# Saving the old node features to DRAM on the sync queue behind the RGCN pair pass (`RgcnBehind.keep` and its `kept` semaphore)

A Trainium2 kernel in raw Bass, reviewed for correctness before it was run.

## The reference

~~~python
import numpy as np
import jax
import jax.numpy as jnp
def _softmax(x, axis=-1):
    return jax.nn.softmax(x, axis=axis)
def _gelu(x):
    return jax.nn.gelu(x, approximate=True)
def _silu(x):
    return jax.nn.silu(x)
def _sigmoid(x):
    return jax.nn.sigmoid(x)
def _layernorm(x, axis=-1, eps=1e-05):
    m = jnp.mean(x, axis=axis, keepdims=True)
    v = jnp.var(x, axis=axis, keepdims=True)
    return (x - m) / jnp.sqrt(v + eps)
def _scatter_add(tgt, idx, src, axis=0):
    return tgt.at[idx].add(src)
def _segment_sum(src, seg, n):
    return jax.ops.segment_sum(src, seg, n)
kernel_name = 'mk_gnn_preln_d4_gnn_r16_8276aa'
def setup_inputs(seed: int=0):
    np.random.seed(seed)
    _w = jnp.asarray
    def _rec_inputs():
        import jax
        import jax.numpy as jnp
        _gk = jax.random.key(seed)
        x = -0.0003713 + 1 * jax.random.normal(jax.random.fold_in(_gk, 1), (6250, 256), jnp.float32)
        src = jax.random.randint(jax.random.fold_in(_gk, 2), (100000,), 0, 6250, jnp.int32)
        dst = jnp.minimum((6250 * jax.random.uniform(jax.random.fold_in(_gk, 3), (100000,)) ** 2.0).astype(jnp.int32), 99999)
        _o = jnp.argsort(dst, stable=True)
        src = src[_o]
        dst = dst[_o]
        edge_attr_3 = -0.000451519 + 1.00018 * jax.random.normal(jax.random.fold_in(_gk, 12), (100000, 3), jnp.float32)
        edge_type_8 = jax.random.randint(jax.random.fold_in(_gk, 14), (100000,), 0, 8, jnp.int32)
        return (x, src, dst, edge_attr_3, edge_type_8)
    x, src, dst, edge_attr_3, edge_type_8 = _rec_inputs()
    def _L0_gnn_setup():
        import jax, jax.numpy as jnp
        import numpy as np
        N_NODES = 3125
        N_EDGES = 50000
        key = jax.random.key(seed)
        k = jax.random.split(key, 7)
        in_feat, inter_dim, out_feat = (256, 256, 256)
        h = jax.random.normal(k[0], (N_NODES, in_feat), dtype=jnp.float32)
        w = jax.random.normal(k[1], (N_EDGES, 3), dtype=jnp.float32)
        edge_src = jax.random.randint(k[2], (N_EDGES,), 0, N_NODES, dtype=jnp.int32)
        edge_dst = jax.random.randint(k[3], (N_EDGES,), 0, N_NODES, dtype=jnp.int32)
        W1 = jax.random.normal(k[4], (inter_dim, in_feat + 3), dtype=jnp.float32) * jnp.sqrt(2.0 / (in_feat + 3 + inter_dim))
        b1 = jnp.zeros((inter_dim,), dtype=jnp.float32)
        W2 = jax.random.normal(k[5], (out_feat, in_feat + inter_dim), dtype=jnp.float32) * jnp.sqrt(2.0 / (in_feat + inter_dim + out_feat))
        return {'h': h, 'w': w, 'edge_src': edge_src, 'edge_dst': edge_dst, 'W1': W1, 'b1': b1, 'W2': W2}
    _L0_gnn_all = _L0_gnn_setup()
    _L0_gnn_in = {k: v for k, v in _L0_gnn_all.items() if k in ('W1', 'b1', 'W2')}
    del _L0_gnn_all
    def _L1_gnn_setup():
        import jax, jax.numpy as jnp
        import numpy as np
        N_NODES = 3125
        N_EDGES = 50000
        D_IN = 256
        D_OUT = 256
        N_REL = 8
        key = jax.random.key(seed)
        k_x, k_ei, k_et, k_w = jax.random.split(key, 4)
        x = jax.random.normal(k_x, (N_NODES, D_IN), dtype=jnp.float32)
        edge_index = jax.random.randint(k_ei, (2, N_EDGES), 0, N_NODES, dtype=jnp.int32)
        edge_type = jax.random.randint(k_et, (N_EDGES,), 0, N_REL, dtype=jnp.int32)
        limit = float(np.sqrt(6.0 / (D_IN + D_OUT)))
        weight = jax.random.uniform(k_w, (N_REL, D_IN, D_OUT), dtype=jnp.float32, minval=-limit, maxval=limit)
        bias = jnp.zeros((D_OUT,), dtype=jnp.float32)
        return {'x': x, 'edge_index': edge_index, 'edge_type': edge_type, 'weight': weight, 'bias': bias}
    _L1_gnn_all = _L1_gnn_setup()
    _L1_gnn_in = {k: v for k, v in _L1_gnn_all.items() if k in ('weight', 'bias')}
    del _L1_gnn_all
    def _L2_gnn_setup():
        import jax, jax.numpy as jnp
        import numpy as np
        N_NODES = 6250
        N_EDGES = 100000
        D_IN = 256
        HEADS = 8
        D_HEAD = 32
        NEG_SLOPE = 0.2
        BN_EPS = 1e-05
        key = jax.random.key(seed)
        ks = jax.random.split(key, 8)
        x = jax.random.normal(ks[0], (N_NODES, D_IN), dtype=jnp.float32)
        edge_index = jax.random.randint(ks[1], (2, N_EDGES), 0, N_NODES, dtype=jnp.int32)
        W = jax.random.normal(ks[2], (D_IN, HEADS * D_HEAD), dtype=jnp.float32) / np.sqrt(D_IN)
        att_src = jax.random.normal(ks[3], (HEADS, D_HEAD), dtype=jnp.float32) / np.sqrt(D_HEAD)
        att_dst = jax.random.normal(ks[4], (HEADS, D_HEAD), dtype=jnp.float32) / np.sqrt(D_HEAD)
        bias = jax.random.normal(ks[5], (HEADS * D_HEAD,), dtype=jnp.float32) * 0.01
        gamma = jnp.ones((HEADS * D_HEAD,), dtype=jnp.float32)
        beta = jnp.zeros((HEADS * D_HEAD,), dtype=jnp.float32)
        return {'x': x, 'edge_index': edge_index, 'W': W, 'att_src': att_src, 'att_dst': att_dst, 'bias': bias, 'gamma': gamma, 'beta': beta}
    _L2_gnn_all = _L2_gnn_setup()
    _L2_gnn_in = {k: v for k, v in _L2_gnn_all.items() if k in ('W', 'att_src', 'att_dst', 'bias', 'gamma', 'beta')}
    del _L2_gnn_all
    def _L3_gnn_setup():
        import jax, jax.numpy as jnp
        import numpy as np
        N_NODES = 6250
        N_EDGES = 200000
        D_FEAT = 256
        LEAKY_ALPHA = 0.2
        key = jax.random.key(seed)
        k1, k2, k3 = jax.random.split(key, 3)
        x = jax.random.normal(k1, (N_NODES, D_FEAT), dtype=jnp.float32)
        edge_index = jax.random.randint(k2, (2, N_EDGES), 0, N_NODES, dtype=jnp.int32)
        W = jax.random.normal(k3, (D_FEAT, D_FEAT), dtype=jnp.float32) * (1.0 / np.sqrt(D_FEAT))
        b = jnp.zeros((D_FEAT,), dtype=jnp.float32)
        return {'x': x, 'edge_index': edge_index, 'W': W, 'b': b}
    _L3_gnn_all = _L3_gnn_setup()
    _L3_gnn_in = {k: v for k, v in _L3_gnn_all.items() if k in ('W', 'b')}
    del _L3_gnn_all
    return {'x': x, 'src': src, 'dst': dst, 'edge_attr_3': edge_attr_3, 'edge_type_8': edge_type_8, 'L0_gnn_W1': _L0_gnn_in['W1'], 'L0_gnn_b1': _L0_gnn_in['b1'], 'L0_gnn_W2': _L0_gnn_in['W2'], 'L1_gnn_weight': _L1_gnn_in['weight'], 'L1_gnn_bias': _L1_gnn_in['bias'], 'L2_gnn_W': _L2_gnn_in['W'], 'L2_gnn_att_src': _L2_gnn_in['att_src'], 'L2_gnn_att_dst': _L2_gnn_in['att_dst'], 'L2_gnn_bias': _L2_gnn_in['bias'], 'L2_gnn_gamma': _L2_gnn_in['gamma'], 'L2_gnn_beta': _L2_gnn_in['beta'], 'L3_gnn_W': _L3_gnn_in['W'], 'L3_gnn_b': _L3_gnn_in['b']}
def reference(x, src, dst, edge_attr_3, edge_type_8, L0_gnn_W1, L0_gnn_b1, L0_gnn_W2, L1_gnn_weight, L1_gnn_bias, L2_gnn_W, L2_gnn_att_src, L2_gnn_att_dst, L2_gnn_bias, L2_gnn_gamma, L2_gnn_beta, L3_gnn_W, L3_gnn_b):
    import jax
    import jax.numpy as jnp
    def _L0_gnn_ref(h, w, edge_src, edge_dst, W1, b1, W2):
        import jax, jax.numpy as jnp
        import numpy as np
        N_NODES = 3125
        N_EDGES = 50000
        m = jnp.concatenate([h[edge_src], w], axis=1)
        tmp = jax.nn.relu(m @ W1.T + b1)
        h_N = jax.ops.segment_sum(tmp, edge_dst, num_segments=h.shape[0])
        h_total = jnp.concatenate([h, h_N], axis=1)
        h_lin = jax.nn.relu(h_total @ W2.T)
        norm = jnp.linalg.norm(h_lin, axis=-1, keepdims=True)
        return h_lin / jnp.maximum(norm, 1e-12)
    def _L1_gnn_ref(x, edge_index, edge_type, weight, bias):
        import jax, jax.numpy as jnp
        import numpy as np
        N_NODES = 3125
        N_EDGES = 50000
        D_IN = 256
        D_OUT = 256
        N_REL = 8
        num_nodes = x.shape[0]
        row, col = (edge_index[0], edge_index[1])
        xt = jnp.einsum('ni,rio->rno', x, weight)
        messages = xt[edge_type, col]
        out = jax.ops.segment_sum(messages, row, num_segments=num_nodes)
        return jax.nn.relu(out + bias)
    def _L2_gnn_ref(x, edge_index, W, att_src, att_dst, bias, gamma, beta):
        import jax, jax.numpy as jnp
        import numpy as np
        N_NODES = 6250
        N_EDGES = 100000
        D_IN = 256
        HEADS = 8
        D_HEAD = 32
        NEG_SLOPE = 0.2
        BN_EPS = 1e-05
        N = x.shape[0]
        H, D = att_src.shape
        xh = (x @ W).reshape(N, H, D)
        a_src = jnp.einsum('nhd,hd->nh', xh, att_src)
        a_dst = jnp.einsum('nhd,hd->nh', xh, att_dst)
        loops = jnp.arange(N, dtype=edge_index.dtype)
        src = jnp.concatenate([edge_index[0], loops])
        dst = jnp.concatenate([edge_index[1], loops])
        e = jax.nn.leaky_relu(a_src[src] + a_dst[dst], NEG_SLOPE)
        m = jax.ops.segment_max(e, dst, num_segments=N)
        e = jnp.exp(e - m[dst])
        denom = jax.ops.segment_sum(e, dst, num_segments=N)
        alpha = e / denom[dst]
        msg = xh[src] * alpha[:, :, None]
        out = jax.ops.segment_sum(msg, dst, num_segments=N).reshape(N, H * D) + bias
        mean = jnp.mean(out, axis=0)
        var = jnp.var(out, axis=0)
        out = (out - mean) * jax.lax.rsqrt(var + BN_EPS) * gamma + beta
        return out + x
    def _L3_gnn_ref(x, edge_index, W, b):
        import jax, jax.numpy as jnp
        import numpy as np
        N_NODES = 6250
        N_EDGES = 200000
        D_FEAT = 256
        LEAKY_ALPHA = 0.2
        N = x.shape[0]
        row = edge_index[0]
        col = edge_index[1]
        ones = jnp.ones(row.shape[0], dtype=x.dtype)
        deg = jax.ops.segment_sum(ones, row, num_segments=N)
        deg_safe = jnp.where(deg > 0, deg, 1.0)
        dinv_sqrt = jnp.where(deg > 0, jax.lax.rsqrt(deg_safe), 0.0)
        w = dinv_sqrt[row] * dinv_sqrt[col]
        h = jax.ops.segment_sum(w[:, None] * x[col], row, num_segments=N)
        h = h @ W + b
        return jnp.where(h >= 0, h, LEAKY_ALPHA * h)
    edge_index = jnp.stack([src, dst])
    h = jnp.maximum(_layernorm(x, axis=-1), 0.0)
    x = x + _L0_gnn_ref(h, edge_attr_3, src, dst, L0_gnn_W1, L0_gnn_b1, L0_gnn_W2)
    h = jnp.maximum(_layernorm(x, axis=-1), 0.0)
    x = x + _L1_gnn_ref(h, edge_index, edge_type_8, L1_gnn_weight, L1_gnn_bias)
    h = jnp.maximum(_layernorm(x, axis=-1), 0.0)
    x = x + _L2_gnn_ref(h, edge_index, L2_gnn_W, L2_gnn_att_src, L2_gnn_att_dst, L2_gnn_bias, L2_gnn_gamma, L2_gnn_beta)
    h = jnp.maximum(_layernorm(x, axis=-1), 0.0)
    x = x + _L3_gnn_ref(h, edge_index, L3_gnn_W, L3_gnn_b)
    return x
_drawn_inputs = setup_inputs
def setup_inputs(seed=0):
    import zlib
    import numpy as np
    out = dict(_drawn_inputs(seed))
    spreads = {'L0_gnn_b1': (0.0, 0.8),
     'L1_gnn_bias': (0.0, 0.304),
     'L2_gnn_gamma': (1.0, 0.2),
     'L2_gnn_beta': (0.0, 0.288),
     'L3_gnn_b': (0.0, 0.455)}
    factors = {'edge_attr_3': 8.0, 'L2_gnn_bias': 8.0}
    for name, (base, spread) in spreads.items():
        noise = np.random.default_rng([zlib.crc32(name.encode()), seed]).standard_normal(out[name].shape)
        drawn = base * np.exp(spread * noise) if base else spread * noise
        out[name] = jnp.asarray(drawn.astype(out[name].dtype))
    for name, factor in factors.items():
        out[name] = (out[name] * factor).astype(out[name].dtype)
    return out
~~~

## The kernel before

This version failed with a semaphore race:

~~~text
SemaphoreRace: DVE (I-19785) waits for semaphore $147 kept_behind_plain_0_src >= 16, which can be met by SP (I-15872) (incremented it to 16) and also by SP (I-15979) (incremented it to 80): on hardware the wait may pass after either.
~~~

Parts that the change does not touch are left out, as marked.

~~~python
from contextlib import ExitStack
import numpy as np
import concourse.bass as bass
from concourse import mybir
F32 = mybir.dt.float32
BF16 = mybir.dt.bfloat16
I32 = mybir.dt.int32
ALU = mybir.AluOpType
ACT = mybir.ActivationFunctionType
AX = mybir.AxisListType
P = 128
D = 256
HEADS, DH = 8, 32
NREL = 8
EPS = 1e-5
SLOPE = 0.2
CUTS = 0.102, 0.184, 0.327, 0.367, 0.388, 0.592
HEAD = 64
U = 16
REC = 8
PLACE = 7
AW = D + HEADS
XW = D + 2 * HEADS
BIG = 1e30
OWN = 7
SPAN = 60.0
LAG = {"edge_mlp": 9, "plain": 8, "attend": 13, "max": 5}
NODE_LAG = 4
PAIR_MODE = {"dst": "edge_mlp", "src": "plain"}
GOT_LAG = {"edge_mlp": 4, "plain": 0}
SHARE = {"edge_mlp": 2, "plain": 2}
AHEAD = 6
EARLY = {"edge_mlp": 12, "plain": 8}
NEED_LAG = {"edge_mlp": 2, "plain": 0}
AWAY = 131072.0
FIRST = 5
# ... lines 37 to 134 left out
def constants(nc, c, ctx):
    sh = c.sh
    sb = lambda name, shape, dt: ctx.enter_context(nc.sbuf_tensor(name, shape, dt))
# ... lines 138 to 150 left out
    with ExitStack() as st:
        sem = lambda name: nc.alloc_semaphore(name)
# ... lines 153 to 189 left out
class Edges:
    def __init__(self, nc, c, kind, ctx):
        sh = c.sh
        sb = lambda name, shape, dt=F32: ctx.enter_context(nc.sbuf_tensor(f"{name}_{kind}", shape, dt))
# ... lines 194 to 198 left out
def list_stage(nc, c, edges, other=None, first=0, end=0):
    sh = c.sh
    NB, ND, COLS, NT = sh.NB, sh.ND, sh.COLS, sh.NT
# ... lines 202 to 206 left out
    with ExitStack() as st:
        sb = lambda name, shape, dt=F32: st.enter_context(nc.sbuf_tensor(f"{name}_{kind}", shape, dt))
        sem = lambda name: nc.alloc_semaphore(f"{name}_{kind}")
# ... lines 210 to 223 left out
        psT = st.enter_context(nc.psum_tensor(f"psT_{kind}", [P, 1024], F32))
        ps = [st.enter_context(nc.psum_tensor(f"ps{k}_{kind}", [P, 512], F32)) for k in range(6)]
# ... lines 226 to 234 left out
        MANY = (P - 1) // 16 * 16
# ... lines 236 to 377 left out
def place_stage(nc, c, edges, first=0, end=0):
    sh = c.sh
    NB, COLS = sh.NB, sh.COLS
    kind = edges.kind
    kept = kind == "src"
    at = HEAD if kept else 0
    many = 1024 // HEAD
    lots = [(d, min(many, NB - d)) for d in range(0, NB, many)] if kept else []
    halves = [(p, min(p + 512, COLS)) for p in range(at, COLS, 512)]
    with ExitStack() as st:
        sb = lambda name, shape, dt=F32: st.enter_context(nc.sbuf_tensor(f"{name}_{kind}", shape, dt))
        sem = lambda name: nc.alloc_semaphore(f"{name}_{kind}")
        pos = sb("pos", [P, COLS])
        same = c.masks if kept else sb("own", [P, 4, COLS], BF16)
        psG = [st.enter_context(nc.psum_tensor(f"psG{k}_{kind}", [P, 1024], F32)) for k in range(4)]
        masked, ranked, raised, padded = sem("masked_here"), sem("ranked_here"), sem("raised"), sem("padded_here")
        placed, lotted, best_of = sem("placed_here"), sem("lotted"), sem("best_of")
        head_end = min(end, max(first, at // U)) if kept else end
        head, scatter = Scatter(nc, c, edges, first, head_end), Scatter(nc, c, edges, head_end, end)
        if kept:
            best, most = sb("best", [P, len(lots), HEAD]), sb("most", [P, HEAD])
            stats, moments = sb("stats", [P, 7, 6]), sb("moments", [P, 7, 2])
# ... lines 400 to 419 left out
        def _(dve):
# ... lines 421 to 423 left out
            for k, (d, n) in enumerate(lots):
                dve.wait_ge(lotted, k + 1)
                nc.vector.tensor_reduce(best[:, k, :], psG[k][:, 0:n * HEAD].rearrange("p (d n) -> p n d", n=HEAD),
                                        AX.X, ALU.max).then_inc(best_of, 1)
            if kept:
                dve.wait_ge(best_of, len(lots))
                nc.vector.tensor_reduce(most[:, :], best[:, :, :].rearrange("p k n -> p n k"), AX.X, ALU.max).then_inc(best_of, 1)
# ... lines 431 to 435 left out
            for n in range(NB + 2):
                if n < NB and not kept:
                    wait_count(dve, ranked, n - 3)
                    nc.vector.tensor_scalar(same[:, n % 4, :], edges.key[:, :], float(n), None, ALU.is_equal).then_inc(masked, 1)
# ... lines 440 to 447 left out
            place(at, COLS)
            if kept:
                ring = Ring(NB, 7)
                gate = Gate(dve, c.passed["dve"])
# ... lines 452 to 456 left out
        def _(pe):
# ... lines 458 to 464 left out
            for d in range(NB):
# ... lines 466 to 469 left out
                for a, z in halves:
                    nc.tensor.matmul(ps[:, a - at:z - at], c.digit_of[0:64 + NB, d:d + 1].to_broadcast([64 + NB, P]),
                                     edges.begins[0:64 + NB, a:z], start=True, stop=False, skip_group_check=True)
                if not kept:
                    pe.wait_ge(masked, d + 1)
                for a, z in halves:
                    last = nc.tensor.matmul(ps[:, a - at:z - at], c.rank_of[:, :], same[:, d if kept else d % 4, a:z],
                                            start=False, stop=True, skip_group_check=True)
                last.then_inc(ranked, 1)
        @block.scalar
        def _(act):
            if kept:
                norm_roots(nc, c, act, roots)
            else:
                act.wait_ge(placed, 1)
        @block.sync
        def _(sp):
            sp.wait_ge(placed, 2 if kept else 1)
class Scatter:
    def __init__(self, nc, c, edges, first, end):
        self.nc, self.edges, self.first, self.end = nc, edges, first, end
        self.gate = Gate(nc.gpsimd, c.passed["pool"])
        if end > first:
            self.left = [nc.alloc_semaphore(f"left{h}_{edges.kind}_from{first}") for h in range(2)]
# ... lines 494 to 516 left out
def edge_pass(nc, c, kind, table, width, index_word, mode, tag=""):
    sh = c.sh
    NT = sh.NT
# ... lines 520 to 525 left out
    with ExitStack() as st:
        sb = lambda name, shape, dt: st.enter_context(nc.sbuf_tensor(f"{name}_{nm}", shape, dt))
        pt = lambda name, shape=(P, 512): st.enter_context(nc.psum_tensor(f"{name}_{nm}", list(shape), F32))
        sem = lambda name: nc.alloc_semaphore(f"{name}_{nm}")
# ... lines 530 to 814 left out
class PairTables:
    def __init__(self, nc, c, kind, st, shared):
        sb = lambda name, shape, dt=F32: st.enter_context(nc.sbuf_tensor(f"{name}_of_{kind}", shape, dt))
        sem = lambda name: nc.alloc_semaphore(f"{name}_of_{kind}")
# ... lines 819 to 863 left out
                                ALU.is_ge).then_inc(self.listed, 1)
        dve.wait_ge(self.summed, len(self.halves))
        for k, (a, z) in enumerate(self.halves):
            bucket, cuts, ends = self.ps[k][:, 0:z - a], self.ps[2 + k][:, 0:z - a], self.ps[4 + k][:, 0:z - a]
            nc.vector.tensor_scalar(base_f[:, a:z], bucket, float(P), None, ALU.mult)
            nc.vector.tensor_scalar(table[0:1, ahead + a:ahead + z], bucket[0:1, :], float(XW), None, ALU.mult)
            nc.vector.scalar_tensor_tensor(done[:, a:z], ends[0:1, :], 1.0, self.tile_no[0:1, a:z], ALU.add, ALU.add)
            link(nc.vector.tensor_tensor(self.at[:, a:z], self.tile_no[:, a:z], cuts, ALU.subtract))
        if self.kind == "src":
            dve.wait_ge(self.flagged, 1)
            nc.vector.tensor_scalar(c.uneven[:, :], psX[0:1, 16:17], 0.0, None, ALU.is_gt)
        nc.vector.tensor_scalar(self.at_i[64:65, :], self.at[64:65, :], most, None, ALU.min)
        nc.vector.tensor_scalar(table[32:33, ahead_rec:ahead_rec + NT], self.at[32:33, :], most, float(P), ALU.min, ALU.mult)
        link(nc.vector.tensor_scalar(table[96:97, ahead_need // share:(ahead_need + NT) // share], self.at[96:97, share - 1::share],
                                     most, 1.0, ALU.min, ALU.add))
        link(nc.vector.tensor_single_scalar(self.at_i[64:65, :], self.at_i[64:65, :], U - 1, ALU.bitwise_and))
        nc.vector.tensor_scalar(table[64:65, ahead_got:ahead_got + NT], self.at_i[64:65, :], float(AW), None,
                                ALU.mult).then_inc(self.told, 1)
    def tensor(self, pe, free):
        nc, c, NB = self.nc, self.c, self.c.sh.NB
        psX = self.ps[6]
        if free is not None:
            pe.wait_ge(free.told, 1)
        nc.tensor.matmul(psX[0:NB, 0:1], c.before[0:NB, 0:NB], c.counts[self.kind][0:NB, 0:1], start=True, stop=True).then_inc(self.begun, 1)
        pe.wait_ge(self.cuts, 1)
        nc.tensor.matmul(psX[0:NB, 8:9], c.upto[0:NB, 0:NB], self.pairs[0:NB, 0:1], start=True, stop=True).then_inc(self.ended, 1)
        pe.wait_ge(self.listed, 1)
        for k, (a, z) in enumerate(self.halves):
            nc.tensor.matmul(self.ps[k][:, 0:z - a], c.ones[0:NB, :], self.past[0:NB, a:z], start=True, stop=True)
            nc.tensor.matmul(self.ps[2 + k][:, 0:z - a], self.cut[0:NB, 0:1].to_broadcast([NB, P]), self.past[0:NB, a:z],
                             start=True, stop=True)
            nc.tensor.matmul(self.ps[4 + k][:, 0:z - a], self.cut[0:NB, 0:1].to_broadcast([NB, P]), self.over[0:NB, a:z],
                             start=True, stop=True).then_inc(self.summed, 1)
        if self.kind == "src":
            pe.wait_ge(self.lates, 1)
            kept = sh_rounds(c) - FIRST
            nc.tensor.matmul(psX[0:1, 16:17], c.ones[0:kept, 0:1], self.late[0:kept, 0:1], start=True, stop=True).then_inc(self.flagged, 1)
def pair_stage(nc, c, edges, first, end):
    sh = c.sh
    with ExitStack() as st:
        tile_no = st.enter_context(nc.sbuf_tensor("tile_no_pairs", [P, sh.NT], F32))
        ps = [st.enter_context(nc.psum_tensor(f"ps{k}_pairs", [P, 512], F32)) for k in range(7)]
        w_part = st.enter_context(nc.sbuf_tensor("w_part", [3, 3, D], BF16))
        w_rest = st.enter_context(nc.sbuf_tensor("w_rest", [3, D], F32))
        w1b = st.enter_context(nc.sbuf_tensor("w1b", [3, D], F32))
        att, prod = [st.enter_context(nc.sbuf_tensor(f"{x}_pairs", [P, 2, D], F32)) for x in ("att", "prod")]
        att_in, att_made = nc.alloc_semaphore("att_in_pairs"), nc.alloc_semaphore("att_made_pairs")
        numbered, w_in, w_split, w_laid, padded = [nc.alloc_semaphore(f"{x}_pairs") for x in (
            "numbered", "w_in", "w_split", "w_laid", "padded")]
        of_dst, of_src = PairTables(nc, c, "dst", st, (tile_no, ps)), PairTables(nc, c, "src", st, (tile_no, ps))
        scatter = Scatter(nc, c, edges, first, end)
        block = st.enter_context(nc.Block())
        @block.sync
        def _(sp):
            sp.dma_start(w1b[:, :], c.w1t_in[D:D + 3, :]).then_inc(w_in, 16)
            sp.dma_start(c.bias1[:, :], row(c.bias1_in, D)).then_inc(att_in, 16)
            sp.dma_start(c.w_att[:, :, 0:D], c.watt_in.rearrange("(k p) n -> p k n", p=P)).then_inc(att_in, 16)
            sp.dma_start(att[:, 0, :], row(c.att_src_in.rearrange("h d -> (h d)"), D)).then_inc(att_in, 16)
            sp.dma_start(att[:, 1, :], row(c.att_dst_in.rearrange("h d -> (h d)"), D)).then_inc(att_in, 16)
            sp.wait_ge(padded, 1)
            sp.wait_ge(w_split, 5)
            for k in range(4):
                for j in range(3):
                    for i in range(3):
                        r = 32 * k + 9 * j + 3 * i
                        sp.dma_start(c.w27[r:r + 3, :], w_part[:, j, :]).then_inc(w_laid, 16)
            sp.wait_ge(w_laid, 36 * 16)
            sp.wait_ge(att_in, 64)
        @block.scalar
        def _(act):
            blank = c.iota[:, :].unsqueeze(1)
            flat = c.acc[:, :, :].rearrange("p b w -> p (b w)")
            whole = (sh.NB + 1) * XW // P
            nc.scalar.activation(flat[:, 0:whole * P].rearrange("p (n q) -> p n q", q=P), blank.to_broadcast([P, whole, P]), ACT.Copy,
                                 scale=0.0)
            nc.scalar.activation(flat[:, whole * P:], c.iota[:, 0:(sh.NB + 1) * XW - whole * P], ACT.Copy, scale=0.0)
        @block.gpsimd
        def _(pool):
            nc.gpsimd.iota(c.due[:, :], pattern=[[0, 1]], base=U * FIRST - LAG["plain"], channel_multiplier=U,
                           allow_small_or_imprecise_dtypes=True)
            nc.gpsimd.iota(tile_no[:, :], pattern=[[1, sh.NT]], base=0, channel_multiplier=0,
                           allow_small_or_imprecise_dtypes=True).then_inc(numbered, 1)
            nc.gpsimd.memset(c.w27[:, :], 0.0).then_inc(padded, 1)
            scatter.run(pool)
        @block.tensor
        def _(pe):
            of_dst.tensor(pe, None)
            of_src.tensor(pe, of_dst)
        @block.vector
        def _(dve):
            dve.wait_ge(numbered, 1)
            of_dst.dve(dve)
            dve.wait_ge(w_in, 16)
            for n, instruction in enumerate((
                    lambda: nc.vector.tensor_copy(w_part[:, 0, :], w1b[:, :]),
                    lambda: nc.vector.tensor_tensor(w_rest[:, :], w1b[:, :], w_part[:, 0, :], ALU.subtract),
                    lambda: nc.vector.tensor_copy(w_part[:, 1, :], w_rest[:, :]),
                    lambda: nc.vector.tensor_tensor(w_rest[:, :], w_rest[:, :], w_part[:, 1, :], ALU.subtract),
                    lambda: nc.vector.tensor_copy(w_part[:, 2, :], w_rest[:, :]))):
                instruction().then_inc(w_split, 1)
                dve.wait_ge(w_split, n + 1)
            of_src.dve(dve)
            dve.wait_ge(att_in, 64)
            n = 0
            for a in range(2):
                for k in range(2):
                    nc.vector.tensor_tensor(prod[:, k, :], c.w_att[:, k, 0:D], att[:, a, :], ALU.mult).then_inc(att_made, 1)
                    n += 1
                    dve.wait_ge(att_made, n)
                    nc.vector.tensor_reduce(c.w_att[:, k, D + HEADS * a:D + HEADS * (a + 1)],
                                            prod[:, k, :].rearrange("p (h d) -> p h d", d=DH), AX.X, ALU.add).then_inc(att_made, 1)
                    n += 1
                    dve.wait_ge(att_made, n)
class Behind:
    def __init__(self, nc, c, st, nm, pairs, lag, added, psS):
        self.nc, self.c, self.nm, self.st = nc, c, nm, st
        self.NB, self.K = c.sh.NB, pairs.rounds - FIRST
        self.added, self.all, self.psS = added, pairs.n, psS
        self.done_by = lambda j: U * (j + FIRST) + 1 - lag
        assert self.NB - self.K == 2 and lag < U
        self.psT, self.psO, self.psR = [self.pt(x) for x in ("psT", "psO", "psR")]
    def sb(self, name, shape):
        return self.st.enter_context(self.nc.sbuf_tensor(f"{name}_behind_{self.nm}", shape, F32))
    def pt(self, name):
        return self.st.enter_context(self.nc.psum_tensor(f"{name}_behind_{self.nm}", [P, 512], F32))
    def sem(self, name):
        return self.nc.alloc_semaphore(f"{name}_behind_{self.nm}")
    def row(self, ap, j, a=0, z=D):
        return ap[:, bass.ds(j, 1), a:z].rearrange("p a d -> p (a d)")
class RgcnBehind(Behind):
    def __init__(self, *args):
        super().__init__(*args)
        NB = self.NB
        self.tmp, self.h, self.hT = [self.sb(x, [P, 2, D]) for x in ("tmp", "h", "hT")]
        self.stats, self.moments, self.scl = self.sb("stats", [P, 2, 6]), self.sb("moments", [P, 2, 2]), self.sb("scl", [P, 2])
        self.cnt, self.deg, self.pos = [self.sb(x, [P, NB]) for x in ("cnt", "deg", "pos")]
        self.z, self.m = self.sb("z", [P, NB, HEADS]), self.sb("m", [P, NB, HEADS])
        self.run, self.most, self.every = [self.sb(x, [P, 3 * HEADS]) for x in ("run", "most", "every")]
        self.dense, self.diag = self.sb("dense", [3 * HEADS, 1]), self.sb("diag", [3 * HEADS, 3 * HEADS])
        self.span, self.widest, self.peaks = self.sb("span", [P, HEADS]), self.sb("widest", [P, 1]), self.sb("peaks", [P, 2, HEADS])
        self.kept, self.sums, self.xs, self.stated, self.begun, self.rooted, self.scaled, self.normed = [self.sem(x) for x in (
            "kept", "sums", "xs", "stated", "begun", "rooted", "scaled", "normed")]
        self.hs, self.turned, self.hTs, self.made, self.outs, self.left, self.zs, self.noted = [self.sem(x) for x in (
            "hs", "turned", "hTs", "made", "outs", "left", "zs", "noted")]
        self.hT_last, self.out_last, self.degs, self.deg_root, self.chain, self.owned = [self.sem(x) for x in (
            "hT_last", "out_last", "degs", "deg_root", "chain", "owned")]
        self.gate = Gate(self.nc.vector, self.c.passed["dve"])
        self.steps = self.sem("end_turned"), self.sem("end_top"), self.sem("end_spread")
    def keep(self, sp, i):
        c, rows = self.c, self.c.sh.LAST if isinstance(i, int) and i == self.NB - 1 else P
        sp.dma_start(c.xold[bass.ds(P * i, rows), :], c.x[0:rows, bass.ds(i, 1), :].rearrange("p a d -> p (a d)")).then_inc(self.kept, 16)
    def sync_end(self, sp):
        c, K, NB = self.c, self.K, self.NB
        sp.wait_ge(self.outs, K + 1)
        sp.dma_start(c.gtab[P * K:P * (K + 1), :], c.acc[:, K, 0:AW]).then_inc(self.left, 16)
        sp.wait_ge(self.out_last, 1)
        sp.dma_start(c.gtab[P * (K + 1):c.sh.N, :], c.acc[0:c.sh.LAST, K + 1, 0:AW]).then_inc(self.left, 16)
        sp.wait_ge(self.kept, 16 * NB)
        sp.wait_ge(self.left, 16 * NB)
    def vector_start(self, dve):
        nc = self.nc
        nc.vector.memset(self.run[:, 0:2 * HEADS], -BIG)
        nc.vector.memset(self.run[:, 2 * HEADS:3 * HEADS], BIG)
        nc.vector.memset(self.c.node[:, self.NB, :], 0.0).then_inc(self.zs, 1)
    def vector(self, dve, j, u):
        nc, c = self.nc, self.c
        if u == 0:
            dve.wait_ge(self.added, self.done_by(j))
            nc.vector.tensor_tensor(self.tmp[:, 0, :], self.row(c.acc, j), c.bias1[:, :], ALU.add).then_inc(self.sums, 1)
            nc.vector.tensor_copy(self.cnt[:, bass.ds(j, 1)], self.row(c.acc, j, D, D + 1))
        if u == 1:
            dve.wait_ge(self.sums, j + 1)
            dve.wait_ge(self.kept, 16 * (j + 1))
            x = self.row(c.x, j)
            nc.vector.scalar_tensor_tensor(x, self.tmp[:, 0, :], 0.0, x, ALU.max, ALU.add).then_inc(self.xs, 1)
        if u == 2:
            dve.wait_ge(self.xs, j + 1)
            self.gate.step()
            nc.vector.bn_stats(self.stats[:, 0, :], self.row(c.x, j)).then_inc(self.stated, 1)
            dve.wait_ge(self.stated, 2 * j + 1)
            self.gate.step()
            nc.vector.bn_aggr(self.moments[:, 0, :], self.stats[:, 0, :]).then_inc(self.stated, 1)
            dve.wait_ge(self.stated, 2 * j + 2)
            nc.vector.tensor_scalar(self.scl[:, 0:1], self.moments[:, 0, 1:2], EPS, None, ALU.add).then_inc(self.begun, 1)
        if u == 4:
            dve.wait_ge(self.rooted, j + 1)
            nc.vector.reciprocal(c.rstd[:, bass.ds(j, 1)], self.scl[:, 0:1]).then_inc(self.scaled, 1)
            dve.wait_ge(self.scaled, j + 1)
            nc.vector.scalar_tensor_tensor(c.nbias[:, bass.ds(j, 1)], self.moments[:, 0, 0:1], -1.0, c.rstd[:, bass.ds(j, 1)],
                                           ALU.mult, ALU.mult).then_inc(self.normed, 1)
        if u == 15:
            dve.wait_ge(self.outs, j + 1)
            self.note(dve, j, 2 * j + 1)
    def note(self, dve, j, zs):
        nc, c = self.nc, self.c
        a_src, a_dst = self.row(c.acc, j, D, AW), self.row(c.acc, j, AW, XW)
        z = self.row(self.z, j, 0, HEADS)
        dve.wait_ge(self.zs, zs)
        nc.vector.tensor_tensor(z, a_src, a_dst, ALU.add).then_inc(self.zs, 1)
        nc.vector.tensor_copy(self.row(c.node, j, 0, HEADS), a_dst)
        top, low = self.run[:, 0:2 * HEADS], self.run[:, 2 * HEADS:3 * HEADS]
        nc.vector.tensor_tensor(top, top, self.row(c.acc, j, D, XW), ALU.max)
        nc.vector.tensor_tensor(low, low, a_src, ALU.min)
        dve.wait_ge(self.zs, zs + 1)
        nc.vector.scalar_tensor_tensor(z, z, SLOPE, z, ALU.mult, ALU.max).then_inc(self.zs, 1)
    def vector_end(self, dve):
        nc, c, K, NB = self.nc, self.c, self.K, self.NB
        most, every, H = self.most, self.every, HEADS
        dve.wait_ge(self.added, self.all)
        nc.vector.tensor_tensor(self.tmp[:, :, :], c.acc[:, K:NB, 0:D], c.bias1[:, :].unsqueeze(1).to_broadcast([P, 2, D]),
                                ALU.add).then_inc(self.sums, 1)
        nc.vector.tensor_copy(self.cnt[:, K:NB], c.acc[:, K:NB, D])
        dve.wait_ge(self.sums, K + 1)
        dve.wait_ge(self.kept, 16 * NB)
        x = c.x[:, K:NB, :]
        nc.vector.scalar_tensor_tensor(x, self.tmp[:, :, :], 0.0, x, ALU.max, ALU.add).then_inc(self.xs, 1)
        dve.wait_ge(self.xs, K + 1)
        for q in range(2):
            last = nc.vector.bn_stats(self.stats[:, q, :], c.x[:, K + q, :])
        last.then_inc(self.stated, 1)
        dve.wait_ge(self.stated, 2 * K + 1)
        for q in range(2):
            last = nc.vector.bn_aggr(self.moments[:, q, :], self.stats[:, q, :])
        last.then_inc(self.stated, 1)
        dve.wait_ge(self.stated, 2 * K + 2)
        nc.vector.tensor_scalar(self.scl[:, :], self.moments[:, :, 1], EPS, None, ALU.add).then_inc(self.begun, 1)
        dve.wait_ge(self.rooted, K + 1)
        nc.vector.reciprocal(c.rstd[:, K:NB], self.scl[:, :]).then_inc(self.scaled, 1)
        dve.wait_ge(self.scaled, K + 1)
        nc.vector.scalar_tensor_tensor(c.nbias[:, K:NB], self.moments[:, :, 0], -1.0, c.rstd[:, K:NB], ALU.mult, ALU.mult).then_inc(self.normed, 1)
        nc.vector.tensor_scalar(self.deg[:, :], self.cnt[:, :], 1.0, None, ALU.max).then_inc(self.degs, 1)
        nc.vector.tensor_scalar(self.pos[:, :], self.cnt[:, :], 0.0, None, ALU.is_gt)
        dve.wait_ge(self.turned, K + 2)
        nc.vector.tensor_copy(self.hT[:, 1, :], self.psR[:, 0:D]).then_inc(self.hT_last, 1)
        dve.wait_ge(self.outs, K + 1)
        self.note(dve, K, 2 * K + 1)
        dve.wait_ge(self.made, K + 2)
        nc.vector.tensor_copy(c.acc[:, K + 1, :], self.psS[0][:, 0:XW]).then_inc(self.out_last, 1)
        dve.wait_ge(self.out_last, 1)
        self.note(dve, K + 1, 2 * K + 3)
        n = [0]
        def link(instruction):
            n[0] += 1
            instruction.then_inc(self.chain, 1)
            dve.wait_ge(self.chain, n[0])
        dve.wait_ge(self.zs, 2 * NB + 1)
        nc.vector.tensor_copy(most[:, 0:2 * H], self.run[:, 0:2 * H])
        link(nc.vector.tensor_scalar(most[:, 2 * H:3 * H], self.run[:, 2 * H:3 * H], -1.0, None, ALU.mult))
        link(all_max(nc, None, dve, self.psR, most, every, 3 * H, self.steps, self.dense, self.diag, c))
        top = every[:, 0:H].unsqueeze(1).to_broadcast([P, NB, H])
        nc.vector.tensor_tensor(self.peaks[:, 0, :], every[:, 0:H], every[:, H:2 * H], ALU.add)
        nc.vector.tensor_copy(self.peaks[:, 1, :], every[:, 0:H])
        link(nc.vector.tensor_tensor(self.m[:, :, :], c.node[:, 0:NB, 0:H], top, ALU.add))
        nc.vector.scalar_tensor_tensor(self.peaks[:, :, :], self.peaks[:, :, :], SLOPE, self.peaks[:, :, :], ALU.mult, ALU.max)
        link(nc.vector.scalar_tensor_tensor(self.m[:, :, :], self.m[:, :, :], SLOPE, self.m[:, :, :], ALU.mult, ALU.max))
        nc.vector.tensor_tensor(self.z[:, :, :], self.z[:, :, :], self.m[:, :, :], ALU.subtract).then_inc(self.owned, 1)
        link(nc.vector.tensor_reduce(c.peak[:, :], self.peaks[:, :, :].rearrange("p a h -> p (a h)"), AX.X, ALU.max))
        nc.vector.tensor_scalar(c.node[:, 0:NB, H:2 * H], self.m[:, :, :], c.peak[:, 0:1], None, ALU.subtract)
        link(nc.vector.tensor_tensor(self.span[:, :], every[:, 0:H], every[:, 2 * H:3 * H], ALU.add))
        link(nc.vector.tensor_reduce(self.widest[:, :], self.span[:, :], AX.X, ALU.max))
        link(nc.vector.tensor_scalar(self.widest[0:1, :], self.widest[0:1, :], SPAN, None, ALU.is_gt))
        nc.vector.tensor_tensor(c.wide[:, :], self.widest[0:1, :], c.uneven[:, :], ALU.max)
        dve.wait_ge(self.deg_root, 1)
        nc.vector.reciprocal(self.deg[:, :], self.deg[:, :]).then_inc(self.degs, 1)
        dve.wait_ge(self.degs, 2)
        nc.vector.tensor_tensor(c.dinv[:, :], self.deg[:, :], self.pos[:, :], ALU.mult)
    def scalar(self, act, j, u):
        nc, c = self.nc, self.c
        if u == 2:
            act.wait_ge(self.begun, j + 1)
            nc.scalar.sqrt(self.scl[:, 0:1], self.scl[:, 0:1]).then_inc(self.rooted, 1)
        if u == 4:
            act.wait_ge(self.normed, j + 1)
            wait_count(act, self.turned, j)
            nc.scalar.activation(self.h[:, 0, :], self.row(c.x, j), ACT.Relu, bias=c.nbias[:, bass.ds(j, 1)],
                                 scale=c.rstd[:, bass.ds(j, 1)]).then_inc(self.hs, 1)
        if u == 6:
            act.wait_ge(self.turned, j + 1)
            wait_count(act, self.made, j)
            nc.scalar.copy(self.hT[:, 0, :], self.psT[:, 0:D]).then_inc(self.hTs, 1)
        if u == 8:
            act.wait_ge(self.made, j + 1)
            nc.scalar.copy(self.row(c.acc, j, 0, XW), self.psO[:, 0:XW]).then_inc(self.outs, 1)
        if u == 9:
            act.wait_ge(self.outs, j + 1)
            act.dma_start(c.gtab[bass.ds(P * j, P), :], self.row(c.acc, j, 0, AW)).then_inc(self.left, 16)
    def scalar_end(self, act):
        nc, c, K, NB = self.nc, self.c, self.K, self.NB
        act.wait_ge(self.begun, K + 1)
        nc.scalar.sqrt(self.scl[:, :], self.scl[:, :]).then_inc(self.rooted, 1)
        act.wait_ge(self.normed, K + 1)
        act.wait_ge(self.turned, K)
        for q in range(2):
            nc.scalar.activation(self.h[:, q, :], c.x[:, K + q, :], ACT.Relu, bias=c.nbias[:, K + q:K + q + 1],
                                 scale=c.rstd[:, K + q:K + q + 1]).then_inc(self.hs, 1)
        act.wait_ge(self.turned, K + 1)
        act.wait_ge(self.made, K)
        nc.scalar.copy(self.hT[:, 0, :], self.psT[:, 0:D]).then_inc(self.hTs, 1)
        act.wait_ge(self.made, K + 1)
        nc.scalar.copy(c.acc[:, K, :], self.psO[:, 0:XW]).then_inc(self.outs, 1)
        act.wait_ge(self.degs, 1)
# ... lines 1165 to 1198 left out
class GcnBehind(Behind):
# ... lines 1200 to 1278 left out
    def tensor_end(self, pe):
        K = self.K
# ... lines 1281 to 1292 left out
def pair_pass(nc, c, kind, table, width, index_word, mode, edges=None, first=0, end=0, tag="", behind=None):
# ... lines 1294 to 1303 left out
    with ExitStack() as st:
        sb = lambda name, shape, dt: st.enter_context(nc.sbuf_tensor(f"{name}_{nm}", shape, dt))
        pt = lambda name, shape=(P, 512): st.enter_context(nc.psum_tensor(f"{name}_{nm}", list(shape), F32))
        sem = lambda name: nc.alloc_semaphore(f"{name}_{nm}")
# ... lines 1308 to 1319 left out
        if mlp:
# ... lines 1321 to 1327 left out
            psF = st.enter_context(nc.psum_tensor(f"psF_{nm}", [P, 1024], BF16))
# ... lines 1329 to 1536 left out
def norm_steps(nc, c, dve, gate, ring, i, buf, stated):
    stats, moments = buf
    G = ring.size
# ... lines 1540 to 1564 left out
def table_stage(nc, c, layer, edges, first, end):
    sh = c.sh
    G = 7
# ... lines 1568 to 1571 left out
    NBK = len(blocks)
    with ExitStack() as st:
        sb = lambda name, shape, dt=F32: st.enter_context(nc.sbuf_tensor(f"{name}_{nm}", shape, dt))
        pt = lambda name: st.enter_context(nc.psum_tensor(f"{name}_{nm}", [P, 512], F32))
        sem = lambda name: nc.alloc_semaphore(f"{name}_{nm}")
# ... lines 1577 to 1579 left out
        SL = G if width < 512 else 3
# ... lines 1581 to 1594 left out
        def _(sp):
# ... lines 1596 to 1602 left out
            def step(i, u):
                t = ring.at(i, u)
                T = ring.count(t) - 1
# ... lines 1606 to 1625 left out
        def _(act):
            def step(i, u):
                if (t := ring.at(i, u)) is not None:
                    T = ring.count(t) - 1
# ... lines 1630 to 1676 left out
def sage_update(nc, c, edges, first, end):
    sh = c.sh
    G = 7
    ring = Ring(sh.NB, G)
    with ExitStack() as st:
        sb = lambda name, shape, dt=F32: st.enter_context(nc.sbuf_tensor(f"{name}_sage", shape, dt))
        pt = lambda name: st.enter_context(nc.psum_tensor(f"{name}_sage", [P, 512], F32))
        sem = lambda name: nc.alloc_semaphore(f"{name}_sage")
# ... lines 1685 to 1706 left out
        def _(act):
            def step(i, u):
                if (t := ring.at(i, u)) is not None:
                    T = ring.count(t) - 1
# ... lines 1711 to 1782 left out
def rgcn_update(nc, c):
    sh = c.sh
    NB = sh.NB
    G = 7
# ... lines 1787 to 1789 left out
    R = len(starts)
    group_of = [max(g for g in range(R) if starts[g] <= T) for T in range(NB)]
    with ExitStack() as st:
        sb = lambda name, shape, dt=F32: st.enter_context(nc.sbuf_tensor(f"{name}_rgcn_again", shape, dt))
        pt = lambda name: st.enter_context(nc.psum_tensor(f"{name}_rgcn_again", [P, 512], F32))
        sem = lambda name: nc.alloc_semaphore(f"{name}_rgcn_again")
# ... lines 1796 to 1813 left out
        def _(sp):
            def send(i, u):
                t = ring.at(i, u)
                T = ring.count(t) - 1
# ... lines 1818 to 1927 left out
def attention_guard(nc, c):
    sh = c.sh
    with ExitStack() as st:
        sb = lambda name, shape, dt=F32: st.enter_context(nc.sbuf_tensor(f"{name}_guard_again", shape, dt))
# ... lines 1932 to 1934 left out
        psR = st.enter_context(nc.psum_tensor("psR_guard_again", [P, 512], F32))
        chain, zs, mosts, alls = [nc.alloc_semaphore(f"{x}_guard_again") for x in ("chain", "zs", "mosts", "alls")]
        steps = [nc.alloc_semaphore(f"{x}_guard_again") for x in ("turned", "top", "spread")]
# ... lines 1938 to 1969 left out
def attention_update(nc, c, tag=""):
    sh = c.sh
    NB, N = sh.NB, sh.N
    F = 4
# ... lines 1974 to 1976 left out
    G = 8
    groups = [(a, min(G, NB - a)) for a in range(0, NB, G)]
    R = len(groups)
    of_two = lambda b: b // 2 + 1
    with ExitStack() as st:
        sb = lambda name, shape, dt=F32: st.enter_context(nc.sbuf_tensor(f"{name}_gat{tag}", shape, dt))
        pt = lambda name: st.enter_context(nc.psum_tensor(f"{name}_gat{tag}", [P, 512], F32))
        sem = lambda name: nc.alloc_semaphore(f"{name}_gat{tag}")
# ... lines 1985 to 2088 left out
        def _(act):
# ... lines 2090 to 2102 left out
            AHEAD_OF = 4
# ... lines 2104 to 2136 left out
def reload_stage(nc, c):
    sh = c.sh
    back = nc.alloc_semaphore("back_reload")
# ... lines 2140 to 2158 left out
def gcn_output(nc, c):
    sh = c.sh
    G = 7
    ring = Ring(sh.NB, G)
    with ExitStack() as st:
        sb = lambda name, shape, dt=F32: st.enter_context(nc.sbuf_tensor(f"{name}_gcn_again", shape, dt))
        pt = lambda name: st.enter_context(nc.psum_tensor(f"{name}_gcn_again", [P, 512], F32))
        sem = lambda name: nc.alloc_semaphore(f"{name}_gcn_again")
# ... lines 2167 to 2177 left out
        def _(sp):
            def step(i, u):
                t = ring.at(i, u)
                T = ring.count(t) - 1
# ... lines 2182 to 2188 left out
        def _(act):
            def step(i, u):
                if (t := ring.at(i, u)) is not None:
                    T = ring.count(t) - 1
# ... lines 2193 to 2240 left out
def gnn_stack(nc, x_in, src_in, dst_in, attr_in, type_in, w1t_in, b1_in, w2t_in, wrel_in, bias1_in, watt_in,
# ... lines 2242 to 2249 left out
    dram = lambda name, shape: nc.dram_tensor("dram_" + name, shape, F32, kind="Internal").ap()
# ... lines 2251 to 2254 left out
    with ExitStack() as ctx:
        sb = lambda name, shape, dt=F32: ctx.enter_context(nc.sbuf_tensor(name, shape, dt))
# ... lines 2257 to 2268 left out
        c.passed = {e: ctx.enter_context(nc.semaphore(f"passed_{e}")) for e in ("sp", "dve", "pool")}
        constants(nc, c, ctx)
        rounds = sh.COLS // U
        with ExitStack() as by_src:
            of_src = Edges(nc, c, "src", by_src)
            cut = [round(rounds * share) for share in CUTS]
            with nc.sbuf_tensor("masks", [P, sh.NB, sh.COLS], BF16) as c.masks:
# ... lines 2276 to 2285 left out
            with nc.sbuf_tensor("sage_sums", [P, sh.NB + 1, XW], F32) as c.acc, nc.sbuf_tensor("w27", [P, D], BF16) as c.w27:
# ... lines 2287 to 2312 left out
def kernel(x, src, dst, edge_attr_3, edge_type_8, L0_gnn_W1, L0_gnn_b1, L0_gnn_W2, L1_gnn_weight, L1_gnn_bias,
# ... lines 2314 to 2325 left out
    args = {k: nc.dram_tensor(k, v.shape, mybir.dt.from_np(v.dtype), kind="ExternalInput").ap() for k, v in arrays.items()}
    out = nc.dram_tensor("out", arrays["x_in"].shape, F32, kind="ExternalOutput").ap()
# ... lines 2328 to 2331 left out
~~~

## The change

While the RGCN edge pass runs, each finished 128-node block is updated in place in `c.x`. Its old value is first copied to `c.xold`, so that a fallback can reload it. The change makes each copy wait for the previous copies on the `kept` semaphore before it is issued. A `kept` count of `16 * (j + 1)` then identifies block `j` as saved, and the sync engine rarely has to wait, because one copy is spread into each round.

~~~diff
--- before.py
+++ after.py
@@ -1010,8 +1010,9 @@
         self.gate = Gate(self.nc.vector, self.c.passed["dve"])
         self.steps = self.sem("end_turned"), self.sem("end_top"), self.sem("end_spread")
     def keep(self, sp, i):
         c, rows = self.c, self.c.sh.LAST if isinstance(i, int) and i == self.NB - 1 else P
+        wait_count(sp, self.kept, 16 * i)
         sp.dma_start(c.xold[bass.ds(P * i, rows), :], c.x[0:rows, bass.ds(i, 1), :].rearrange("p a d -> p (a d)")).then_inc(self.kept, 16)
     def sync_end(self, sp):
         c, K, NB = self.c, self.K, self.NB
         sp.wait_ge(self.outs, K + 1)
~~~

## The check

The check is the build for the chip, then a run in the instruction-level simulator with its race detector on. The run must end, and the outputs must be finite and agree with the reference within bounds. The ways it can end:

A. it passes
B. a data race: two accesses to the same memory (SBUF, PSUM or DRAM) that nothing orders, a PSUM bank conflict among them
C. a semaphore race: a wait that different increments can meet, or an increment or clear that is not ordered with a wait and can change what the wait sees
D. deadlock or hang: instructions wait on each other for ever, whether the build finds the cycle, the simulator stops, or the run times out
E. NaN or inf turns up in an output or on the way
F. wrong values: finite, but they differ from the reference by more than the check allows
G. a read of memory that was never written or still holds another tile's data, or an access out of bounds
H. the build refuses the kernel: no space, an operand or instruction that the hardware rules do not allow, or a check of the builder such as low-precision accumulation
I. the chip stops the program with an error

## The review, before the run

**The fault reported before.** All copies in `keep` raise one semaphore by 16 and were issued with no wait between them. The vector engine's `dve.wait_ge(self.kept, 16 * (j + 1))` at `u == 1` for j = 0 needs 16, and five copies (count 80) could be out by then. As the Trainium skill page "DMA: Bandwidth & Descriptors" says, DMAs in flight on one semaphore may fill a count in any order. Block 0 could then be overwritten while its copy was still reading it.

**The new wait, by numbers.** Copy i now follows `wait_count(sp, self.kept, 16 * i)`.
- Copy 0 needs nothing. Copy 1 waits for 16, which only copy 0 can give. Copy 4 waits for 64, which needs copies 0 to 3.
- At most one copy is in flight, so the increments form a chain. The increment to 80 comes after the increment to 16.
- DVE's wait for `16 * (j + 1)` is therefore first met by copy j alone. The later waits for `16 * NB` (784 with NB = 49) need all the copies.

**Form of the wait.** `i` may be a loop register. `wait_count(act, self.turned, j)` already takes such a value, `16 * (j + 1)` is already waited for, and `P * i` is already formed in `keep`. A first value of zero is the case `wait_count` already serves.

**Deadlock.** SP waits only for a copy it issued itself, provided the calls come as i = 0, 1, 2 and so on. The old meaning of `kept` already needed that order. The callers are not shown. The two reported increments lie 107 instruction numbers apart for four further copies, which suits one copy per round. `sync_end` waits for `outs` only after the copies.

**`c.x`.** DVE writes block j after `kept`, and the last two blocks after `16 * NB`. ACT reads the block after `normed`, which follows `xs`. Safe.

**`tmp`, `scl`, `moments`.** `sums`, `xs`, `stated`, `begun`, `rooted` and `scaled` order each step. `scl` is rewritten only after `rooted` and the reciprocal of the trip before. Safe.

**`h`, `hT`, `psT`, `psO`.** ACT waits for `turned` j before it rewrites `h`, and for `made` j before it rewrites `hT`. It reads PSUM after `turned` and `made` j + 1. The ACT side is closed. The PE side is not shown.

**`acc` block j.** DVE reads it at `u == 0`. ACT overwrites it at `u == 8`, down the chain from `normed`. The gtab copy and `note` wait for `outs`. Safe.

**`zs`.** The memset gives 1 and each `note` gives 2. Trip j waits for 2j + 1 and then 2j + 2. The end waits for 2·NB + 1, which equals 1 + 2(K + 2). This agrees, and `run` is covered by the same waits.

**`left`.** ACT's 47 copies and SP's two share one semaphore, but the only wait in the shown code is for the total, `16 * NB`. No partial set of copies can meet it.

**End counts.** `scalar_end` gives `hs` K + 2 and `outs` K + 1. `vector_end` waits for `turned` K + 2, `made` K + 2 and `outs` K + 1, which is consistent.

**Numerics and shapes.** These are unchanged. The short last block has `LAST` rows only when `i` is a Python integer, so the final copy must be outside a register loop.

**Least trust.** The doubt lies in what the earlier stop hid. DVE stopped at its first `kept` wait, so `self.gate.step()` at `u == 2`, the `tensor` part, `GcnBehind` and the later stages may not have run under the race detector. Another DMA semaphore with several copies in flight and a partial wait would give the same class of error. Nothing in the shown code has that form.

Chances: A 60%, B 9%, C 15%, D 5%, E 1%, F 5%, G 3%, H 1%, I 1%.

Forecast: A

## The result

The version passed the check. It also gave the right result on a Trainium2 chip.

## Why

**The pair of versions.** The two versions differ by one line, `wait_count(sp, self.kept, 16 * i)`. Without it the run was refused because DVE's wait for `kept` >= 16 could be met by an increment to 16 and by one to 80. With it the check passes, so that line removed the reported race.

**Why the wait was ambiguous.** Every copy in `keep` ends in `.then_inc(self.kept, 16)`. A count of 80 is five copies, and nothing in `keep` made a later copy wait for an earlier one. The DVE wait `dve.wait_ge(self.kept, 16 * (j + 1))` asks for a particular copy when j = 0, but the semaphore holds only a sum.

**Why it is now exact.** Copy i is issued only after the count has reached `16 * i`, that is, after copies 0 to i - 1 are complete.
- Copy 1 waits for 16, and only copy 0 can have given it.
- Copy 4 waits for 64, so the step to 80 follows the step to 16.
- When the count first reaches `16 * (j + 1)`, copy j has completed and no later copy has been issued.

DVE may then run `nc.vector.scalar_tensor_tensor(x, self.tmp[:, 0, :], 0.0, x, ALU.max, ALU.add)` over block j, because the reader of the old value is finished.

**Why SP does not hang.** The new wait comes before `sp.dma_start` in `keep` and, if the calls come as i = 0, 1, 2 and so on, asks only for copies issued earlier in SP's own order. The callers are not printed; the run ended, which agrees with calls in that order.

**Slips that would have broken it (not run).**
- With `16 * (i - 1)`, copies 0 and 1 could be in flight together, and the wait for 16 would again have two possible sources.
- With `16 * (i + 1)`, SP would wait for the increment of the very copy it is about to issue, and would stop for ever at i = 0.

**A neighbour that needs no such line.** `left` also collects many copies, from ACT and from SP. The wait printed for it is `sp.wait_ge(self.left, 16 * NB)`, the total of 47 + 2 = 49 copies. No smaller set can reach 784, so the copies may complete in any order. `att_in` (four copies, wait 64) and `w_laid` (36 copies, wait `36 * 16`) follow the same pattern.

**The rest of the block update.** `sums` and `xs` order the steps on `tmp` and `c.x`. ACT reads `c.x` only after `normed`, which follows `xs`. `zs` starts at 1 from the memset and gains 2 per `note`, so 49 blocks give 99, which is the final wait `2 * NB + 1`. The change touches no arithmetic.

**What is not settled.** The evidence does not show whether the run took a path that reads `c.xold` back, so the right result need not vouch for the saved values. It does not show what the added wait costs SP in time. Whether the earlier version would have given wrong numbers on a chip is also open, since its failure was the detector's report.

## On a chip

On a chip a DMA's semaphore count can climb by one per engine as data lands, so with several DMAs in flight on one semaphore a wait on a partial sum can pass early. That behaviour rests on the Trainium skill's page "DMA: Bandwidth & Descriptors"; by the code, `kept` has one copy in flight at a time, so only that copy's full 16 can meet the wait. The version did give the right result on a Trainium2 chip.

## The review in hindsight

The forecast was right. The deciding step was "At most one copy is in flight, so the increments form a chain", worked through with the counts 16, 64 and 80, which are the values the new line waits for and the earlier report names. The review also separated `left` correctly: in the printed code that semaphore is waited on only for its total, so it needs no chain there.

One argument was weaker than it looked. The distance of 107 instruction numbers was said to suit "one copy per round"; two numbers do not fix where the copies stand in a loop, and the absence of a hang rests rather on the order of the calls, which the pass bears out. The doubt about faults hidden behind the first stop was fair, and the pass closes it for this check.

## What to carry to other kernels

When several DMAs raise one semaphore and a consumer waits for a partial count, have the issuing engine wait, before each DMA, for the full count of those before it, or give each one in flight its own semaphore. A wait for the total of all the DMAs does not have this ambiguity; check that the semaphore starts at zero and that nothing else raises it. When such a wait is added on the issuing engine, count its threshold for the first two trips: one step too low leaves two sources for the consumer's wait, and one step too high makes the engine wait for its own unissued copy.
